# A change to a kernel

A Trainium2 kernel in raw Bass. Each change is traced through the code before it is run; then its result is given, and at the end why.

## The inputs

The reference program's inputs, by name, type and shape:

~~~text
dense_ctx: float32 [512, 16]
ids: int32 [512, 64]
tbl_0: float32 [1000, 16]
tbl_1: float32 [1250, 16]
tbl_2: float32 [125000, 16]
tbl_3: float32 [12500, 16]
tbl_4: float32 [1250, 16]
tbl_5: float32 [1250, 16]
tbl_6: float32 [1250, 16]
tbl_7: float32 [12500, 16]
tbl_8: float32 [125000, 16]
tbl_9: float32 [1000, 16]
tbl_10: float32 [12500, 16]
tbl_11: float32 [1250, 16]
tbl_12: float32 [12500, 16]
tbl_13: float32 [12500, 16]
tbl_14: float32 [125000, 16]
tbl_15: float32 [125000, 16]
tbl_16: float32 [12500, 16]
tbl_17: float32 [1250, 16]
tbl_18: float32 [125000, 16]
tbl_19: float32 [1250, 16]
tbl_20: float32 [1250, 16]
tbl_21: float32 [1000, 16]
tbl_22: float32 [12500, 16]
tbl_23: float32 [125000, 16]
tbl_24: float32 [1250, 16]
tbl_25: float32 [1000, 16]
tbl_26: float32 [12500, 16]
tbl_27: float32 [1000, 16]
tbl_28: float32 [12500, 16]
tbl_29: float32 [12500, 16]
tbl_30: float32 [125000, 16]
tbl_31: float32 [1000, 16]
tbl_32: float32 [12500, 16]
tbl_33: float32 [125000, 16]
tbl_34: float32 [12500, 16]
tbl_35: float32 [1250, 16]
tbl_36: float32 [125000, 16]
tbl_37: float32 [1250, 16]
tbl_38: float32 [12500, 16]
tbl_39: float32 [1000, 16]
tbl_40: float32 [12500, 16]
tbl_41: float32 [1250, 16]
tbl_42: float32 [1000, 16]
tbl_43: float32 [125000, 16]
tbl_44: float32 [125000, 16]
tbl_45: float32 [1000, 16]
tbl_46: float32 [125000, 16]
tbl_47: float32 [1250, 16]
tbl_48: float32 [1250, 16]
tbl_49: float32 [1000, 16]
tbl_50: float32 [1000, 16]
tbl_51: float32 [125000, 16]
tbl_52: float32 [1250, 16]
tbl_53: float32 [1000, 16]
tbl_54: float32 [1000, 16]
tbl_55: float32 [1250, 16]
tbl_56: float32 [125000, 16]
tbl_57: float32 [1000, 16]
tbl_58: float32 [1000, 16]
tbl_59: float32 [1000, 16]
tbl_60: float32 [1000, 16]
tbl_61: float32 [1000, 16]
tbl_62: float32 [1250, 16]
tbl_63: float32 [1250, 16]
W_top1: float32 [400, 512]
b_top1: float32 [512]
W_top2: float32 [512, 256]
b_top2: float32 [256]
W_top3: float32 [256, 1]
L0_rec_W0: float32 [4096, 128]
L0_rec_W1: float32 [8192, 128]
L0_rec_W2: float32 [8192, 128]
~~~

## The kernel

This version passes the check below.

~~~python
from contextlib import ExitStack
import concourse.bass as bass
from concourse import mybir
F32 = mybir.dt.float32
F32R = mybir.dt.float32r
I32 = mybir.dt.int32
U32 = mybir.dt.uint32
ALU = mybir.AluOpType
ACT = mybir.ActivationFunctionType
AX_X = mybir.AxisListType.X
P = 128
FIELDS, DIM, BATCH = 64, 16, 512
NF = 128
CH = 512
SAMPLES = CH // DIM
CHUNKS = BATCH * DIM // CH
PER_BLOCK = P // SAMPLES
BLOCKS = CHUNKS // PER_BLOCK
XA, RB = 8, 16
N_X = FIELDS // XA
N_Y = FIELDS // RB
N_H = NF // RB
PAIR = 2
SUB = CH // P
SUB_B = P // DIM
HALF_B = SUB_B // 2
RING = 4
PROD = 6
HI = 3
RAW_AT = range(8)
LAG = 2
W1_PARTS = 4
W2_I, W2_SLOTS = 4, 2
STEP_F = P // SAMPLES
STEPS = FIELDS // STEP_F
QUARTERS = N_Y
HIDDEN1, HIDDEN2, DENSE = 512, 256, 16
ORDER = [(1, 0), (1, 1), (1, 2), (1, 3), (1, 4), (1, 5), (0, 0), (0, 1), (0, 2), (0, 3), (1, 6), (1, 7)]
def groups_for(order):
    return [(layer, c, a, j) for j, (layer, c) in enumerate(order)
            for a in range(0, N_X if layer else 2 * c + 2, PAIR)]
L0 = groups_for([(0, c) for c in range(N_Y)])
GROUPS = groups_for(ORDER)
GROUPS_LAST = groups_for([x for x in ORDER if x[0]])
L0_AT = [g for g, x in enumerate(GROUPS) if x[0] == 0]
L0_END = L0_AT[-1] + 1
N_G, N_R = len(GROUPS), N_Y + N_H
W0_TILES = [(c, a) for c in range(N_Y) for a in range(2 * c + 2)]
W0_BACK = [(c, a) for c, a in W0_TILES if a < 2 * c]
def quarter(k):
    return slice(k * STEPS // QUARTERS, (k + 1) * STEPS // QUARTERS)
KINDS = [("pool", "dve", "pool", "raw" if c in RAW_AT else "dve") for c in range(N_H)]
def kind_of(group):
    layer, c, a, _ = group
    return KINDS[c][a // PAIR] if layer else "raw"
def places(groups, *kinds):
    return [g for g, x in enumerate(groups) if kind_of(x) in kinds]
def split_places(groups):
    return places(groups, "pool", "dve")
N_SPLIT, N_POOL, N_DVE = (len(places(GROUPS, *k)) for k in (("pool", "dve"), ("pool",), ("dve",)))
W1_SPLIT = {(c, a + i): n for n, (c, a, i) in enumerate(
    (c, a, i) for c in range(N_H) for a in range(0, N_X, PAIR) if KINDS[c][a // PAIR] != "raw" for i in range(PAIR))}
W1_RAW = {(c, a + i): n for n, (c, a, i) in enumerate(
    (c, a, i) for c in range(N_H) for a in range(0, N_X, PAIR) if KINDS[c][a // PAIR] == "raw" for i in range(PAIR))}
XCOL_AT = 0
H2T_AT = 6
G_AT = (9, 13)
F_LOADS = FIELDS // W2_I
F_AT = tuple(16 + 3 * k // 2 for k in range(F_LOADS))
X_LOADS_AT = 5
X_STORE_AT = 38
RHS_LEAD = 8
NEXT_H_AT = L0_END + 4
def first_of(groups, g):
    return g == 0 or groups[g - 1][3] != groups[g][3]
def first_place(groups, j):
    return next(g for g, x in enumerate(groups) if x[3] == j)
def groups_before(t, g):
    return t * N_G + (len(L0) + g)
def rhs_before(t, j):
    return t * N_R + (N_Y + j)
def prod_slot(q, g):
    return (len(L0) + N_G * (q + 1) + g) % PROD
assert PER_BLOCK * N_G % PROD == 0 and N_SPLIT % HI == 0
def back(groups, start, g, depth, *kinds):
    here = places(groups, *kinds)
    ahead = L0 if start else GROUPS
    there = [x - len(ahead) for x in places(ahead, *kinds)]
    every = there + here
    at = every.index(g) - depth
    return every[at] if at >= 0 else None
def side_before(bt, q):
    if q < 0:
        return 0
    return bt * (4 * PER_BLOCK + 1) + (1 + 4 * q)
def build(nc, ins, out):
    with ExitStack() as ctx:
        def sb(name, shape, dt=F32):
            return ctx.enter_context(nc.sbuf_tensor(f"{name}_sb", shape, dt))
        def psum(name, shape):
            return ctx.enter_context(nc.psum_tensor(name, shape, F32))
        def sem(name):
            return ctx.enter_context(nc.semaphore(name))
        x_dram = nc.dram_tensor("x_scratch", [FIELDS, CHUNKS * CH], F32, kind="Internal").ap()
        h1_dram = nc.dram_tensor("h1_scratch", [NF, CHUNKS * CH], F32, kind="Internal").ap()
        ident = sb("ident", [P, P])
        mask = sb("mask", [P, HALF_B])
        w0 = sb("w0", [P, len(W0_TILES), NF])
        w1_raw = sb("w1_raw", [P, len(W1_RAW), NF])
        w1_hi = sb("w1_hi", [P, len(W1_SPLIT), NF], F32R)
        w1_lo = sb("w1_lo", [P, len(W1_SPLIT), NF], F32R)
        w2 = sb("w2", [P, W2_SLOTS, W2_I, NF])
        ids = sb("ids", [P, CHUNKS, STEPS], I32)
        table_rows = sb("table_rows", [P, STEPS], I32)
        rows_now = sb("rows_now", [P, STEPS], I32)
        rows = sb("rows", [P, 2, STEPS, DIM])
        xt = sb("xt", [FIELDS, CH])
        x_tiles = sb("x_tiles", [P, 2, N_X, CH])
        rhs_ring = sb("rhs_ring", [P, RING, CH])
        hi = sb("hi", [P, HI, PAIR, CH], F32R)
        ring_at = -(-nc.sbuf_base // 32) * 32
        sb("prod_space", [P, PROD, PAIR, CH])
        prod = nc.alloc_sbuf_tensor_at("prod_sb", [P, PROD, PAIR, CH], F32, offset=ring_at)
        lo = nc.alloc_sbuf_tensor_at("lo_sb", [P, PROD, PAIR, CH], F32R, offset=ring_at)
        h1 = sb("h1", [NF, CH])
        h2 = sb("h2", [NF, CH])
        h2t = sb("h2t", [P, SUB, NF])
        xcol = sb("xcol", [P, 2, SUB, FIELDS])
        xdiag = sb("xdiag", [P, 2, HALF_B, FIELDS])
        gsum = sb("gsum", [NF, FIELDS, P])
        z = sb("z", [NF, 3, BATCH])
        w0_back = x_tiles[:, 1].rearrange("p a n -> p (a n)")[:, 0:len(W0_BACK) * NF]
        w1_whole = gsum[:].rearrange("p i b -> p (i b)")[:, 0:len(W1_SPLIT) * NF]
        w1_parts = [slice(k * len(W1_SPLIT) * NF // W1_PARTS, (k + 1) * len(W1_SPLIT) * NF // W1_PARTS) for k in range(W1_PARTS)]
        w1_hi_flat = w1_hi[:].rearrange("p k n -> p (k n)")
        w1_lo_flat = w1_lo[:].rearrange("p k n -> p (k n)")
        top = x_tiles[:, 0].rearrange("p a n -> p (a n)")
        wt1 = top[:, 0:4 * HIDDEN1].rearrange("p (k n) -> p k n", k=4)
        wt2 = top[:, 2048:2048 + 4 * HIDDEN2].rearrange("p (k n) -> p k n", k=4)
        wt3 = top[:, 3072:3072 + 2]
        bt1 = top[:, 3080:3084]
        bt2 = top[:, 3088:3090]
        dense = top[0:DENSE, 3584:3584 + BATCH]
        hid1 = x_tiles[:, 1, 0:4, :]
        hid2 = x_tiles[:, 1, 4:6, :]
        y = x_tiles[0:1, 1, 6, :]
        acc = psum("acc", [P, 2, CH])
        rhs = psum("rhs", [P, 2, CH])
        prod_ps = psum("prod_ps", [P, PAIR, CH])
        side = psum("side", [P, 2, CH])
        ids_loaded = sem("ids_loaded")
        consts_loaded = sem("consts_loaded")
        w0_loaded = sem("w0_loaded")
        w0_summed = sem("w0_summed")
        w1_loaded = [sem(f"w1_loaded{k}") for k in range(W1_PARTS)]
        w1_raw_loaded = sem("w1_raw_loaded")
        w1_hi_ready = sem("w1_hi_ready")
        w1_lo_ready = sem("w1_lo_ready")
        w2_loaded = [sem(f"w2_loaded{k}") for k in range(W2_SLOTS)]
        w2_free = sem("w2_free")
        top_loaded = sem("top_loaded")
        rows_known = sem("rows_known")
        first_gathered = [sem(f"first_gathered{k}") for k in range(QUARTERS)]
        rows_gathered = sem("rows_gathered")
        first_stored = [sem(f"first_stored{k}") for k in range(QUARTERS)]
        x_stored = sem("x_stored")
        x_first_loaded = [sem(f"x_first_loaded{k}") for k in range(QUARTERS)]
        xt_loaded = sem("xt_loaded")
        x_loaded = [sem(f"x_loaded{k}") for k in range(2)]
        rhs_loaded = [sem(f"rhs_loaded{k}") for k in range(RING)]
        rhs_ready = sem("rhs_ready")
        prod_ready = sem("prod_ready")
        hi_ready = sem("hi_ready")
        lo_pool_ready = sem("lo_pool_ready")
        lo_dve_ready = sem("lo_dve_ready")
        prod_used = sem("prod_used")
        h1_copied = sem("h1_copied")
        h1_stored = sem("h1_stored")
        h2_copied = sem("h2_copied")
        side_filled = sem("side_filled")
        side_copied = sem("side_copied")
        xdiag_ready = sem("xdiag_ready")
        z_summed = sem("z_summed")
        hid_done = sem("hid_done")
        hid_copied = sem("hid_copied")
        y_stored = sem("y_stored")
        pe_passed = sem("pe_passed")
        pool_passed = sem("pool_passed")
        block = ctx.enter_context(nc.Block())
        def each_chunk(eng, chunk):
            chunk(0, -1, 0)
            with eng.Fori(0, BLOCKS - 1) as bt:
                for q in range(PER_BLOCK):
                    chunk(bt, q, bt * PER_BLOCK + (q + 1))
            for q in range(PER_BLOCK - 1):
                chunk(BLOCKS - 1, q, (BLOCKS - 1) * PER_BLOCK + q + 1)
        def is_last(t):
            return isinstance(t, int) and t == CHUNKS - 1
        def groups_of(t):
            return GROUPS_LAST if is_last(t) else GROUPS
        def gathers(t):
            return not isinstance(t, int) or t + 2 < CHUNKS
        def wait_lo(eng, kind, t, index):
            if kind == "pool":
                eng.wait_ge(lo_pool_ready, t * N_POOL + (index + 1))
            else:
                eng.wait_ge(lo_dve_ready, t * N_DVE + (index + 1))
        @block.sync
        def _(sp):
            def x_tile_rows(a, t):
                src = x_dram[a * XA:(a + 1) * XA, bass.ds(t * CH, CH)]
                return src.unsqueeze(1).to_broadcast([XA, RB, CH])
            def load_x(t, par):
                for a in range(N_X):
                    sp.dma_start(x_tiles[:, par, a, :], x_tile_rows(a, t)).then_inc(x_loaded[par], 16)
            def load_xt(t):
                sp.dma_start(xt[:], x_dram[:, bass.ds(t * CH, CH)]).then_inc(xt_loaded, 16)
            def store_rows(t, slot, steps, stored):
                for f in range(STEP_F):
                    dst = x_dram[STEP_F * steps.start + f:STEP_F * steps.stop:STEP_F, bass.ds(t * CH, CH)]
                    sp.dma_start(dst.rearrange("s (b d) -> b s d", d=DIM),
                                 rows[f * SAMPLES:(f + 1) * SAMPLES, slot, steps, :]).then_inc(stored, 16)
            def load_rhs(slot, src):
                rep = src.unsqueeze(0).to_broadcast([XA, RB, CH])
                sp.dma_start(rhs_ring[:, slot, :], rep).then_inc(rhs_loaded[slot], 16)
            def first_x(k):
                sp.wait_ge(first_stored[k], 16 * STEP_F)
                for a in range(k * N_X // QUARTERS, (k + 1) * N_X // QUARTERS):
                    sp.dma_start(x_tiles[:, 0, a, :], x_tile_rows(a, 0)).then_inc(x_first_loaded[k], 16)
                load_rhs(k % RING, x_dram[k * RB:(k + 1) * RB, 0:CH])
            sp.dma_start(ids[:], ins["ids_steps"]).then_inc(ids_loaded, 16)
            sp.dma_start(table_rows[:], ins["table_rows"]).then_inc(ids_loaded, 16)
            sp.dma_start(w0[:], ins["w0_tiles"]).then_inc(w0_loaded, 16)
            sp.dma_start(w0_back, ins["w0_back"]).then_inc(w0_loaded, 16)
            for k in range(QUARTERS):
                sp.wait_ge(first_gathered[k], 16 * STEPS // QUARTERS)
                store_rows(0, 0, quarter(k), first_stored[k])
                if k:
                    first_x(k - 1)
            first_x(QUARTERS - 1)
            for k, part in enumerate(w1_parts):
                sp.dma_start(w1_whole[:, part], ins["w1_split"][:, part]).then_inc(w1_loaded[k], 16)
            sp.dma_start(w1_raw[:], ins["w1_raw"]).then_inc(w1_raw_loaded, 16)
            load_xt(0)
            sp.dma_start(ident[:], ins["identity"]).then_inc(consts_loaded, 16)
            sp.dma_start(mask[:], ins["sample_mask"]).then_inc(consts_loaded, 16)
            sp.wait_ge(rows_gathered, 16 * STEPS)
            store_rows(1, 1, slice(0, STEPS), x_stored)
            def w2_load(bt, k):
                sp.wait_ge(w2_free, bt * F_LOADS + (k + 1))
                sp.dma_start(w2[:, k % W2_SLOTS], ins["w2_rows"][:, k * W2_I:(k + 1) * W2_I, :]).then_inc(
                    w2_loaded[k % W2_SLOTS], 16)
            def load_place(q, t, j, last=False):
                if not (q < 0 and N_Y + j < RING):
                    sp.wait_ge(rhs_ready, rhs_before(t, j - (RING - 1)))
                layer, c = next((x[0], x[1]) for x in (GROUPS_LAST if last else GROUPS) if x[3] == j)
                source, cols = (h1_dram, bass.ds(t * CH, CH)) if layer else (x_dram, bass.ds(t * CH + CH, CH))
                load_rhs((N_Y + j) % RING, source[c * RB:(c + 1) * RB, cols])
            def first_places(t, q):
                sp.wait_ge(h1_stored, t * 16 + 16)
                for j in range(2):
                    load_place(q, t, j)
            first_places(0, -1)
            def chunk(bt, q, t):
                last = is_last(t)
                w2_done = 0
                for g in range(len(groups_of(t))):
                    if g == X_LOADS_AT:
                        sp.wait_ge(prod_ready, groups_before(t, 0))
                        if q < 0:
                            sp.wait_ge(w0_summed, N_Y - 1)
                        if not last:
                            sp.wait_ge(x_stored, t * (16 * STEP_F) + 16 * STEP_F)
                        if not last:
                            load_x(t + 1, q % 2)
                            sp.wait_ge(side_copied, side_before(bt, q) + 1)
                            load_xt(t + 1)
                        else:
                            for dst, src in (
                                (wt1[:, 0:3, :], ins["W_top1"][0:3 * P, :].rearrange("(k p) n -> p k n", p=P)),
                                (wt1[0:DENSE, 3, :], ins["W_top1"][3 * P:3 * P + DENSE, :]),
                                (wt2, ins["W_top2"].rearrange("(k p) n -> p k n", p=P)),
                                (wt3, ins["w_top3_cols"]), (bt1, ins["b_top1_cols"]),
                                (bt2, ins["b_top2_cols"]), (dense, ins["dense_rows"]),
                            ):
                                sp.dma_start(dst, src).then_inc(top_loaded, 16)
                    for j in range(2, N_H if last else N_R):
                        start = first_place(groups_of(t), j)
                        earliest = 0 if groups_of(t)[start][0] else X_LOADS_AT
                        if g == max(start - RHS_LEAD, earliest):
                            load_place(q, t, j, last)
                    while q == 3 and w2_done < F_LOADS and F_AT[max(w2_done - W2_SLOTS, 0)] < g:
                        w2_load(bt, w2_done)
                        w2_done += 1
                    if g == X_STORE_AT and gathers(t):
                        sp.wait_ge(rows_gathered, t * (16 * STEPS) + 16 * STEPS * 2)
                        store_rows(t + 2, (q + 1) % 2, slice(0, STEPS), x_stored)
                    if g == NEXT_H_AT and not last:
                        first_places(t + 1, (q + 1) % PER_BLOCK)
                for k in range(w2_done, F_LOADS if q == 3 else 0):
                    w2_load(bt, k)
            each_chunk(sp, chunk)
            for k in range(F_LOADS):
                w2_load(BLOCKS - 1, k)
            sp.wait_ge(hid_copied, 7)
            sp.dma_start(out.rearrange("b o -> o b"), y).then_inc(y_stored, 16)
            sp.wait_ge(y_stored, 16)
        @block.gpsimd
        def _(pool):
            def gather(t, slot, k, gathered):
                if k == 0:
                    pool.tensor_tensor(rows_now[:], ids[:, bass.ds(t, 1), :].rearrange("p o s -> p (o s)"),
                                       table_rows[:], ALU.add).then_inc(rows_known, 1)
                    pool.wait_ge(rows_known, t + 1)
                    pool.sem_inc(pool_passed, 1)
                for s in range(STEPS)[quarter(k)]:
                    pool.indirect_dma_start(
                        rows[:, slot, s, :], None, ins["tables"],
                        bass.IndirectOffsetOnAxis(ap=rows_now[:, s:s + 1].bitcast(U32), axis=0),
                    ).then_inc(gathered, 16)
            def diagonal(bt, q, half):
                for s in range(2 * half, 2 * half + 2):
                    src = xcol[:, q % 2, s, :].unsqueeze(1).to_broadcast([P, HALF_B, FIELDS])
                    on = mask[:].unsqueeze(2).to_broadcast([P, HALF_B, FIELDS])
                    pool.tensor_tensor(xdiag[:, s % 2], src, on, ALU.mult).then_inc(xdiag_ready, 1)
            def chunk(bt, q, t):
                groups = groups_of(t)
                before = side_before(bt, q)
                g_uses = before + 2
                for g, x in enumerate(groups):
                    if g == 0 and q >= 0:
                        pool.wait_ge(side_copied, before)
                        diagonal(bt, q, 0)
                    if g == G_AT[0] + 1 and q >= 0:
                        pool.wait_ge(side_filled, g_uses + 1)
                        diagonal(bt, q, 1)
                    if x[0] == 0 and first_of(groups, g) and gathers(t):
                        if x[1] == 0:
                            pool.wait_ge(rows_gathered, t * (16 * STEPS) + 16 * STEPS)
                            if q < 0:
                                for k in range(QUARTERS):
                                    pool.wait_ge(first_stored[k], 16 * STEP_F)
                            else:
                                pool.wait_ge(x_stored, t * (16 * STEP_F))
                        gather(t + 2, (q + 1) % 2, x[1], rows_gathered)
                    if kind_of(x) == "pool":
                        subtract(groups, q, t, g)
            def subtract(groups, q, t, g):
                e, slot = split_places(groups).index(g), prod_slot(q, g)
                pool.wait_ge(hi_ready, t * N_SPLIT + (e + 1))
                pool.tensor_tensor(lo[:, slot], prod[:, slot], hi[:, e % HI].bitcast(F32),
                                   ALU.subtract).then_inc(lo_pool_ready, 1)
            pool.wait_ge(ids_loaded, 32)
            for k in range(QUARTERS):
                gather(0, 0, k, first_gathered[k])
            for k in range(QUARTERS):
                pool.wait_ge(first_gathered[k], 16 * STEPS // QUARTERS)
            for k in range(QUARTERS):
                gather(1, 1, k, rows_gathered)
            pool.wait_ge(consts_loaded, 32)
            each_chunk(pool, chunk)
            pool.wait_ge(side_copied, side_before(BLOCKS - 1, 2) + 4)
            diagonal(BLOCKS - 1, 3, 0)
            pool.wait_ge(side_filled, side_before(BLOCKS - 1, 2) + 4 + 2)
            diagonal(BLOCKS - 1, 3, 1)
        @block.vector
        def _(dve):
            dve.wait_ge(w0_loaded, 32)
            for c in range(1, N_Y):
                there = w0[:, W0_TILES.index((c, 0)):W0_TILES.index((c, 2 * c)), :].rearrange("p t n -> p (t n)")
                at = W0_BACK.index((c, 0)) * NF
                dve.tensor_tensor(there, there, w0_back[:, at:at + 2 * c * NF], ALU.add).then_inc(w0_summed, 1)
            def split_w1(k):
                dve.wait_ge(w1_hi_ready, k + 1)
                dve.tensor_tensor(w1_lo_flat[:, w1_parts[k]], w1_whole[:, w1_parts[k]],
                                  w1_hi_flat[:, w1_parts[k]].bitcast(F32), ALU.subtract).then_inc(w1_lo_ready, 1)
            def operands(par, a, bank):
                return x_tiles[:, par, a:a + PAIR, :], rhs[:, bank:bank + 1, :].to_broadcast([P, PAIR, CH])
            def sum_over_d(layer, src, t):
                dve.tensor_reduce(
                    z[:, layer, bass.ds(t * SAMPLES, SAMPLES)], src[:].rearrange("p (b d) -> p b d", d=DIM),
                    AX_X, ALU.add).then_inc(z_summed, 1)
            for g, (_, c, a, j) in enumerate(L0):
                if first_of(L0, g):
                    dve.wait_ge(rhs_ready, j + 1)
                    dve.wait_ge(x_first_loaded[c], 16 * N_X // QUARTERS)
                if g >= PROD:
                    dve.wait_ge(prod_used, g - (PROD - 1))
                dve.tensor_tensor(prod[:, g % PROD], *operands(0, a, j % 2), ALU.mult).then_inc(prod_ready, 1)
            for k in range(W1_PARTS // 2):
                split_w1(k)
            dve.wait_ge(h1_copied, 1)
            sum_over_d(0, h1, 0)
            for k in range(W1_PARTS // 2, W1_PARTS):
                split_w1(k)
            def product(groups, bt, q, t, g):
                layer, c, a, j = groups[g]
                kind = kind_of(groups[g])
                if first_of(groups, g):
                    dve.wait_ge(rhs_ready, rhs_before(t, j) + 1)
                if layer == 0 and g == L0_AT[0]:
                    dve.wait_ge(x_loaded[q % 2], 16 * N_X if q < 0 else bt * (32 * N_X) + 16 * N_X * (1 + (q + 1) // 2))
                par = (q + 1) % 2 if layer else q % 2
                if kind == "dve":
                    d = places(groups, "dve").index(g)
                    if q >= 0 or d > 0:
                        dve.wait_ge(lo_dve_ready, t * N_DVE + d)
                    dve.tensor_tensor(prod_ps[:], *operands(par, a, j % 2), ALU.mult).then_inc(prod_ready, 1)
                    return
                wait_slot(t, g)
                dve.tensor_tensor(prod[:, prod_slot(q, g)], *operands(par, a, j % 2), ALU.mult).then_inc(prod_ready, 1)
            def wait_slot(t, g):
                dve.wait_ge(prod_used, groups_before(t, g - (PROD - 1)))
            def subtract(groups, q, t, g):
                e = split_places(groups).index(g)
                dve.wait_ge(hi_ready, t * N_SPLIT + (e + 1))
                wait_slot(t, g)
                dve.tensor_tensor(lo[:, prod_slot(q, g)], prod_ps[:], hi[:, e % HI].bitcast(F32),
                                  ALU.subtract).then_inc(lo_dve_ready, 1)
            def chunk(bt, q, t):
                last = is_last(t)
                groups = groups_of(t)
                for g in range(len(groups)):
                    if g == 8 and q >= 0:
                        dve.wait_ge(h2_copied, t)
                        sum_over_d(1, h2, t - 1)
                    if g == L0_END + 3 and not last:
                        dve.wait_ge(h1_copied, t + 2)
                        sum_over_d(0, h1, t + 1)
                    product(groups, bt, q, t, g)
                    if g > 0 and kind_of(groups[g - 1]) == "dve":
                        subtract(groups, q, t, g - 1)
            each_chunk(dve, chunk)
            dve.wait_ge(h2_copied, CHUNKS)
            sum_over_d(1, h2, CHUNKS - 1)
        @block.scalar
        def _(act):
            def copy_rhs(slot, bank, loads, free):
                act.wait_ge(rhs_loaded[slot], loads)
                if free is not None:
                    act.wait_ge(prod_ready, free)
                act.activation(rhs[:, bank, :], rhs_ring[:, slot, :], ACT.Copy).then_inc(rhs_ready, 1)
            def copy_h1(t, bank):
                first = isinstance(t, int) and t == 0
                act.wait_ge(prod_used, len(L0) if first else groups_before(t, L0_END - N_G))
                if not first:
                    act.wait_ge(h1_stored, t * 16)
                    act.wait_ge(z_summed, 1 if isinstance(t, int) and t == 1 else t * 2 - 2)
                act.activation(h1[:], acc[:, bank, :], ACT.Copy).then_inc(h1_copied, 1)
                act.wait_ge(h1_copied, t + 1)
                act.dma_start(h1_dram[:, bass.ds(t * CH, CH)], h1[:]).then_inc(h1_stored, 16)
            def copy_h2(t, bank):
                act.wait_ge(prod_used, groups_before(t + 1, 0) - (len(L0) if is_last(t) else 0))
                act.activation(h2[:], acc[:, bank, :], ACT.Copy).then_inc(h2_copied, 1)
            def copy_h2t(before):
                act.wait_ge(side_filled, before + 1)
                act.activation(h2t[:].rearrange("p s n -> p (s n)"), side[:, 0, :], ACT.Copy).then_inc(side_copied, 1)
            def copy_g(q, use, before):
                act.wait_ge(side_filled, before + 1)
                for m in range(2):
                    for s in range(2):
                        b0 = q * SAMPLES + (2 * use + s) * SUB_B + m * HALF_B
                        done = act.activation(
                            gsum[:, :, b0:b0 + HALF_B].rearrange("p i b -> p b i"),
                            side[:, m, s * 256:(s + 1) * 256].rearrange("p (b i) -> p b i", i=FIELDS), ACT.Copy)
                done.then_inc(side_copied, 1)
            def copy_z3(bt, before):
                act.wait_ge(side_filled, before + 1)
                act.activation(z[:, 2, bass.ds(bt * P, P)], side[:, 0, 0:P], ACT.Copy).then_inc(side_copied, 1)
            def round_hi(groups, q, t, g):
                e = split_places(groups).index(g)
                act.wait_ge(prod_ready, groups_before(t, g) + 1)
                gone = back(groups, q < 0, g, HI, "pool", "dve")
                if gone is not None:
                    act.wait_ge(prod_used, groups_before(t, gone + 1))
                if kind_of(groups[g]) == "dve":
                    src = prod_ps[:]
                else:
                    src = prod[:, prod_slot(q, g)]
                act.activation(hi[:, e % HI], src, ACT.Copy).then_inc(hi_ready, 1)
            def round_w1(k):
                act.wait_ge(w1_loaded[k], 16)
                act.activation(w1_hi_flat[:, w1_parts[k]], w1_whole[:, w1_parts[k]], ACT.Copy).then_inc(w1_hi_ready, 1)
            for c in range(N_Y):
                copy_rhs(c % RING, c % 2, 16, None if c < 2 else sum(1 for x in L0 if x[3] <= c - 2))
            for k in range(W1_PARTS // 2):
                round_w1(k)
            copy_h1(0, 0)
            for k in range(W1_PARTS // 2, W1_PARTS):
                round_w1(k)
            def chunk(bt, q, t):
                last = is_last(t)
                groups = groups_of(t)
                before = side_before(bt, q)
                def copy(j):
                    if j < 2:
                        done = -(N_X // PAIR) if j == 0 else 0
                    else:
                        done = sum(1 for x in groups if x[3] <= j - 2)
                    slot = (N_Y + j) % RING
                    loads = t * (16 * N_R // RING) + 16 * ((N_Y + j) // RING + 1)
                    copy_rhs(slot, j % 2, loads, groups_before(t, done))
                def side_work(g, before):
                    if g == XCOL_AT:
                        if q >= 0:
                            copy_h2(t - 1, q % 2)
                        act.wait_ge(side_filled, before + 1)
                        act.activation(xcol[:, (q + 1) % 2], side[:, 0, 0:SUB * FIELDS].rearrange("p (s f) -> p s f", s=SUB),
                                       ACT.Copy).then_inc(side_copied, 1)
                        before = before + 1
                    if q >= 0 and g == H2T_AT:
                        copy_h2t(before)
                        before = before + 1
                    if q >= 0 and g in G_AT:
                        copy_g(q, G_AT.index(g), before)
                        before = before + 1
                    if g == L0_END and not last:
                        copy_h1(t + 1, q % 2)
                    return before
                for g in range(len(groups)):
                    j = groups[g][3]
                    if first_of(groups, g):
                        if j == 0:
                            copy(0)
                        if j + 1 <= groups[-1][3]:
                            copy(j + 1)
                    if kind_of(groups[g]) != "raw":
                        round_hi(groups, q, t, g)
                    if g >= LAG:
                        before = side_work(g - LAG, before)
                for g in range(len(groups) - LAG, len(groups)):
                    before = side_work(g, before)
                if q == 3:
                    copy_z3(bt, before)
            each_chunk(act, chunk)
            tail = side_before(BLOCKS - 1, 2) + 4
            copy_h2(CHUNKS - 1, (CHUNKS - 1) % 2)
            copy_h2t(tail)
            for use in range(2):
                copy_g(PER_BLOCK - 1, use, tail + 1 + use)
            copy_z3(BLOCKS - 1, tail + 3)
            act.wait_ge(top_loaded, 16 * 7)
            for m in range(4):
                act.wait_ge(hid_done, m + 1)
                act.activation(hid1[:, m, :], rhs[:, m % 2, :], ACT.Relu, bias=bt1[:, m:m + 1]).then_inc(hid_copied, 1)
            for m in range(2):
                act.wait_ge(hid_done, 5 + m)
                act.activation(hid2[:, m, :], acc[:, m, :], ACT.Relu, bias=bt2[:, m:m + 1]).then_inc(hid_copied, 1)
            act.wait_ge(hid_done, 7)
            act.activation(y, side[0:1, 0, :], ACT.Copy).then_inc(hid_copied, 1)
        @block.tensor
        def _(pe):
            def layer0(g, n, slot, bank):
                _, c, a, _ = L0[g]
                pe.wait_ge(prod_ready, n + 1)
                for i in range(PAIR):
                    mm = pe.matmul(acc[:, bank, :], w0[:, W0_TILES.index((c, a + i)), :], prod[:, slot, i, :],
                                   start=g == 0 and i == 0, stop=g == len(L0) - 1 and i == PAIR - 1,
                                   skip_group_check=True)
                mm.then_inc(prod_used, 1)
            def layer1(groups, q, t, g):
                _, c, a, _ = groups[g]
                kind = kind_of(groups[g])
                bank = acc[:, (q + 1) % 2, :]
                first, last = g == 0, g == len(groups) - 1
                if kind == "raw":
                    slot = prod_slot(q, g)
                    pe.wait_ge(prod_ready, groups_before(t, g) + 1)
                    for i in range(PAIR):
                        mm = pe.matmul(bank, w1_raw[:, W1_RAW[c, a + i], :], prod[:, slot, i, :],
                                       start=False, stop=last and i == PAIR - 1, skip_group_check=True)
                    mm.then_inc(prod_used, 1)
                    return
                e = split_places(groups).index(g)
                pe.wait_ge(hi_ready, t * N_SPLIT + (e + 1))
                for i in range(PAIR):
                    w = W1_SPLIT[c, a + i]
                    pe.matmul(bank, w1_hi[:, w, :], hi[:, e % HI, i, :], start=first and i == 0, stop=False,
                              skip_group_check=True)
                    pe.matmul(bank, w1_lo[:, w, :], hi[:, e % HI, i, :], start=False, stop=False,
                              skip_group_check=True)
                wait_lo(pe, kind, t, places(groups, kind).index(g))
                for i in range(PAIR):
                    mm = pe.matmul(bank, w1_hi[:, W1_SPLIT[c, a + i], :], lo[:, prod_slot(q, g), i, :], start=False,
                                   stop=last and i == PAIR - 1, skip_group_check=True)
                mm.then_inc(prod_used, 1)
            def turn_h2(before):
                pe.wait_ge(side_copied, before)
                for s in range(SUB):
                    last = pe.transpose(side[:, 0, s * P:(s + 1) * P], h2[:, s * P:(s + 1) * P], ident[:])
                last.then_inc(side_filled, 1)
            def form_g(bt, q, use, before):
                pe.wait_ge(side_copied, before)
                pe.wait_ge(xdiag_ready, bt * (PER_BLOCK * SUB) + (q * SUB + 2 * use + 2))
                for s in range(2):
                    for m in range(2):
                        half = slice(m * 64, (m + 1) * 64)
                        mm = pe.matmul(side[:, m, s * 256:(s + 1) * 256], h2t[half, 2 * use + s, :],
                                       xdiag[half, s].rearrange("p b i -> p (b i)"),
                                       start=True, stop=True, skip_group_check=True)
                mm.then_inc(side_filled, 1)
            def contract_w2(bt, k, before):
                if k == 0:
                    pe.wait_ge(side_copied, before)
                pe.wait_ge(w2_loaded[k % W2_SLOTS], bt * (16 * F_LOADS // W2_SLOTS) + 16 * (k // W2_SLOTS + 1))
                for i in range(W2_I):
                    mm = pe.matmul(side[:, 0, 0:P], w2[:, k % W2_SLOTS, i, :], gsum[:, k * W2_I + i, :],
                                   start=k == 0 and i == 0, stop=k == F_LOADS - 1 and i == W2_I - 1,
                                   skip_group_check=True)
                mm.then_inc(w2_free, 1)
                if k == F_LOADS - 1:
                    pe.drain().then_inc(side_filled, 1)
            pe.sem_inc(w2_free, W2_SLOTS)
            pe.wait_ge(w0_summed, N_Y - 1)
            for g in range(len(L0)):
                layer0(g, g, g % PROD, 0)
            pe.wait_ge(w1_lo_ready, W1_PARTS)
            pe.wait_ge(w1_raw_loaded, 16)
            pe.wait_ge(consts_loaded, 32)
            def chunk(bt, q, t):
                groups = groups_of(t)
                before = side_before(bt, q)
                loads = 0
                for g, (layer, c, a, j) in enumerate(groups):
                    if g == 0:
                        pe.wait_ge(h1_copied, t + 1)
                    if g == XCOL_AT:
                        if q >= 0:
                            pe.wait_ge(side_copied, before)
                        pe.wait_ge(xt_loaded, t * 16 + 16)
                        pe.sem_inc(pe_passed, 1)
                        for s in range(SUB):
                            mm = pe.transpose(side[:, 0, s * FIELDS:(s + 1) * FIELDS], xt[:, s * P:(s + 1) * P],
                                              ident[0:FIELDS, 0:FIELDS])
                        mm.then_inc(side_filled, 1)
                        before = before + 1
                    if q >= 0 and g == H2T_AT:
                        pe.wait_ge(h2_copied, t)
                        turn_h2(before)
                        before = before + 1
                    if q >= 0 and g in G_AT:
                        form_g(bt, q, G_AT.index(g), before)
                        before = before + 1
                    if q == 3 and g in F_AT:
                        contract_w2(bt, loads, before)
                        loads += 1
                    if layer == 0:
                        layer0(L0_AT.index(g), groups_before(t, g), prod_slot(q, g), q % 2)
                    else:
                        layer1(groups, q, t, g)
            each_chunk(pe, chunk)
            pe.wait_ge(h2_copied, CHUNKS)
            tail = side_before(BLOCKS - 1, 2) + 4
            turn_h2(tail)
            for use in range(2):
                form_g(BLOCKS - 1, PER_BLOCK - 1, use, tail + 1 + use)
            for k in range(F_LOADS):
                contract_w2(BLOCKS - 1, k, tail + 3)
            pe.wait_ge(top_loaded, 16 * 7)
            pe.wait_ge(z_summed, 2 * CHUNKS)
            pe.wait_ge(side_copied, tail + 4)
            for m in range(4):
                if m >= 2:
                    pe.wait_ge(hid_copied, m - 1)
                for k in range(3):
                    pe.matmul(rhs[:, m % 2, :], wt1[:, k, m * P:(m + 1) * P], z[:, k, :], start=k == 0, stop=False)
                pe.matmul(rhs[:, m % 2, :], wt1[0:DENSE, 3, m * P:(m + 1) * P], dense,
                          start=False, stop=True).then_inc(hid_done, 1)
            for m in range(2):
                for k in range(4):
                    pe.wait_ge(hid_copied, k + 1)
                    mm = pe.matmul(acc[:, m, :], wt2[:, k, m * P:(m + 1) * P], hid1[:, k, :], start=k == 0, stop=k == 3)
                mm.then_inc(hid_done, 1)
            for k in range(2):
                pe.wait_ge(hid_copied, 5 + k)
                mm = pe.matmul(side[0:1, 0, :], wt3[:, k:k + 1], hid2[:, k, :], start=k == 0, stop=k == 1)
            mm.then_inc(hid_done, 1)
def kernel(**inputs):
    import numpy as np
    import concourse.bacc as bacc
    from concourse.bass_utils import run_bass_kernel_spmd
    f = {k: np.ascontiguousarray(np.asarray(v)) for k, v in inputs.items()}
    tables = [f[f"tbl_{i}"] for i in range(FIELDS)]
    arrays = {"tables": np.concatenate(tables)}
    first_row = np.cumsum([0] + [len(x) for x in tables[:-1]]).astype(np.int32).reshape(STEPS, STEP_F)
    arrays["table_rows"] = np.ascontiguousarray(np.repeat(first_row.T, SAMPLES, axis=0))
    by_step = f["ids"].reshape(CHUNKS, SAMPLES, STEPS, STEP_F).transpose(3, 1, 0, 2)
    arrays["ids_steps"] = np.ascontiguousarray(by_step.reshape(P, CHUNKS, STEPS))
    for name in ("W_top1", "W_top2"):
        arrays[name] = f[name]
    pairs0 = f["L0_rec_W0"].reshape(FIELDS, FIELDS, NF)
    there, other = [], []
    for c, a in W0_TILES:
        i, j = slice(a * XA, (a + 1) * XA), slice(c * RB, (c + 1) * RB)
        there.append(pairs0[i, j].reshape(P, NF))
        if (c, a) in W0_BACK:
            other.append(pairs0[j, i].transpose(1, 0, 2).reshape(P, NF))
    arrays["w0_tiles"] = np.ascontiguousarray(np.stack(there, 1))
    arrays["w0_back"] = np.ascontiguousarray(np.concatenate(other, 1))
    pairs1 = f["L0_rec_W1"].reshape(N_X, XA, N_H, RB, NF)
    w1_tiles = pairs1.transpose(1, 3, 2, 0, 4).reshape(P, N_H, N_X, NF)
    arrays["w1_split"] = np.ascontiguousarray(np.concatenate([w1_tiles[:, c, a] for c, a in W1_SPLIT], 1))
    arrays["w1_raw"] = np.ascontiguousarray(np.stack([w1_tiles[:, c, a] for c, a in W1_RAW], 1))
    arrays["w2_rows"] = np.ascontiguousarray(f["L0_rec_W2"].reshape(FIELDS, NF, NF).transpose(1, 0, 2))
    arrays["w_top3_cols"] = np.ascontiguousarray(f["W_top3"].reshape(2, P).T)
    arrays["b_top1_cols"] = np.ascontiguousarray(f["b_top1"].reshape(4, P).T)
    arrays["b_top2_cols"] = np.ascontiguousarray(f["b_top2"].reshape(2, P).T)
    arrays["dense_rows"] = np.ascontiguousarray(f["dense_ctx"].T)
    arrays["identity"] = np.eye(P, dtype=np.float32)
    arrays["sample_mask"] = np.ascontiguousarray(np.tile(np.kron(np.eye(HALF_B), np.ones((DIM, 1))), (2, 1)).astype(np.float32))
    nc = bacc.Bacc("TRN2", target_bir_lowering=False, num_devices=1)
    ins = {k: nc.dram_tensor(k, a.shape, mybir.dt.from_np(a.dtype), kind="ExternalInput").ap() for k, a in arrays.items()}
    out = nc.dram_tensor("out", (BATCH, 1), F32, kind="ExternalOutput").ap()
    build(nc, ins, out)
    r = run_bass_kernel_spmd(nc, [arrays], core_ids=[0])
    return r.results[0]["out"]
~~~

## The check

Each version is built for the chip and then run in the instruction-level simulator with its race detector on. The run must end, and the outputs must be finite and agree with the reference within bounds. A version can fail by a data race, a semaphore race, a deadlock, NaN or inf, wrong values, a read of memory that it has not written, or a refusal by the build. The simulator fills memory that was never written with NaN and refuses most reads of bytes that still belong to an earlier tile.

## Change 1, to the kernel above

~~~diff
--- before.py
+++ after.py
@@ -101,7 +101,7 @@
             return ctx.enter_context(nc.psum_tensor(name, shape, F32))
         def sem(name):
             return ctx.enter_context(nc.semaphore(name))
-        x_dram = nc.dram_tensor("x_scratch", [FIELDS, CHUNKS * CH], F32, kind="Internal").ap()
+        x_dram = nc.dram_tensor("x_scratch", [CHUNKS, FIELDS, CH], F32, kind="Internal").ap()
         h1_dram = nc.dram_tensor("h1_scratch", [NF, CHUNKS * CH], F32, kind="Internal").ap()
         ident = sb("ident", [P, P])
         mask = sb("mask", [P, HALF_B])
@@ -205,29 +205,24 @@
                 eng.wait_ge(lo_pool_ready, t * N_POOL + (index + 1))
             else:
                 eng.wait_ge(lo_dve_ready, t * N_DVE + (index + 1))
+        def x_of(t):
+            return x_dram[bass.ds(t, 1)].rearrange("o f n -> (o f) n")
+        def x_tile_rows(a, t):
+            src = x_of(t)[a * XA:(a + 1) * XA, :]
+            return src.unsqueeze(1).to_broadcast([XA, RB, CH])
+        def load_rhs(eng, slot, src):
+            rep = src.unsqueeze(0).to_broadcast([XA, RB, CH])
+            eng.dma_start(rhs_ring[:, slot, :], rep).then_inc(rhs_loaded[slot], 16)
         @block.sync
         def _(sp):
-            def x_tile_rows(a, t):
-                src = x_dram[a * XA:(a + 1) * XA, bass.ds(t * CH, CH)]
-                return src.unsqueeze(1).to_broadcast([XA, RB, CH])
             def load_x(t, par):
                 for a in range(N_X):
                     sp.dma_start(x_tiles[:, par, a, :], x_tile_rows(a, t)).then_inc(x_loaded[par], 16)
             def load_xt(t):
-                sp.dma_start(xt[:], x_dram[:, bass.ds(t * CH, CH)]).then_inc(xt_loaded, 16)
+                sp.dma_start(xt[:], x_of(t)).then_inc(xt_loaded, 16)
             def store_rows(t, slot, steps, stored):
-                for f in range(STEP_F):
-                    dst = x_dram[STEP_F * steps.start + f:STEP_F * steps.stop:STEP_F, bass.ds(t * CH, CH)]
-                    sp.dma_start(dst.rearrange("s (b d) -> b s d", d=DIM),
-                                 rows[f * SAMPLES:(f + 1) * SAMPLES, slot, steps, :]).then_inc(stored, 16)
-            def load_rhs(slot, src):
-                rep = src.unsqueeze(0).to_broadcast([XA, RB, CH])
-                sp.dma_start(rhs_ring[:, slot, :], rep).then_inc(rhs_loaded[slot], 16)
-            def first_x(k):
-                sp.wait_ge(first_stored[k], 16 * STEP_F)
-                for a in range(k * N_X // QUARTERS, (k + 1) * N_X // QUARTERS):
-                    sp.dma_start(x_tiles[:, 0, a, :], x_tile_rows(a, 0)).then_inc(x_first_loaded[k], 16)
-                load_rhs(k % RING, x_dram[k * RB:(k + 1) * RB, 0:CH])
+                dst = x_of(t)[STEP_F * steps.start:STEP_F * steps.stop, :]
+                sp.dma_start(dst.rearrange("(s f) (b d) -> (f b) s d", f=STEP_F, d=DIM), rows[:, slot, steps, :]).then_inc(stored, 16)
             sp.dma_start(ids[:], ins["ids_steps"]).then_inc(ids_loaded, 16)
             sp.dma_start(table_rows[:], ins["table_rows"]).then_inc(ids_loaded, 16)
             sp.dma_start(w0[:], ins["w0_tiles"]).then_inc(w0_loaded, 16)
@@ -235,9 +230,6 @@
             for k in range(QUARTERS):
                 sp.wait_ge(first_gathered[k], 16 * STEPS // QUARTERS)
                 store_rows(0, 0, quarter(k), first_stored[k])
-                if k:
-                    first_x(k - 1)
-            first_x(QUARTERS - 1)
             for k, part in enumerate(w1_parts):
                 sp.dma_start(w1_whole[:, part], ins["w1_split"][:, part]).then_inc(w1_loaded[k], 16)
             sp.dma_start(w1_raw[:], ins["w1_raw"]).then_inc(w1_raw_loaded, 16)
@@ -254,8 +246,8 @@
                 if not (q < 0 and N_Y + j < RING):
                     sp.wait_ge(rhs_ready, rhs_before(t, j - (RING - 1)))
                 layer, c = next((x[0], x[1]) for x in (GROUPS_LAST if last else GROUPS) if x[3] == j)
-                source, cols = (h1_dram, bass.ds(t * CH, CH)) if layer else (x_dram, bass.ds(t * CH + CH, CH))
-                load_rhs((N_Y + j) % RING, source[c * RB:(c + 1) * RB, cols])
+                source = h1_dram[:, bass.ds(t * CH, CH)] if layer else x_of(t + 1)
+                load_rhs(sp, (N_Y + j) % RING, source[c * RB:(c + 1) * RB, :])
             def first_places(t, q):
                 sp.wait_ge(h1_stored, t * 16 + 16)
                 for j in range(2):
@@ -270,7 +262,7 @@
                         if q < 0:
                             sp.wait_ge(w0_summed, N_Y - 1)
                         if not last:
-                            sp.wait_ge(x_stored, t * (16 * STEP_F) + 16 * STEP_F)
+                            sp.wait_ge(x_stored, t * 16 + 16)
                         if not last:
                             load_x(t + 1, q % 2)
                             sp.wait_ge(side_copied, side_before(bt, q) + 1)
@@ -339,9 +331,9 @@
                             pool.wait_ge(rows_gathered, t * (16 * STEPS) + 16 * STEPS)
                             if q < 0:
                                 for k in range(QUARTERS):
-                                    pool.wait_ge(first_stored[k], 16 * STEP_F)
+                                    pool.wait_ge(first_stored[k], 16)
                             else:
-                                pool.wait_ge(x_stored, t * (16 * STEP_F))
+                                pool.wait_ge(x_stored, t * 16)
                         gather(t + 2, (q + 1) % 2, x[1], rows_gathered)
                     if kind_of(x) == "pool":
                         subtract(groups, q, t, g)
@@ -478,10 +470,16 @@
                 else:
                     src = prod[:, prod_slot(q, g)]
                 act.activation(hi[:, e % HI], src, ACT.Copy).then_inc(hi_ready, 1)
+            def first_x(k):
+                act.wait_ge(first_stored[k], 16)
+                for a in range(k * N_X // QUARTERS, (k + 1) * N_X // QUARTERS):
+                    act.dma_start(x_tiles[:, 0, a, :], x_tile_rows(a, 0)).then_inc(x_first_loaded[k], 16)
+                load_rhs(act, k % RING, x_dram[0, k * RB:(k + 1) * RB, :])
             def round_w1(k):
                 act.wait_ge(w1_loaded[k], 16)
                 act.activation(w1_hi_flat[:, w1_parts[k]], w1_whole[:, w1_parts[k]], ACT.Copy).then_inc(w1_hi_ready, 1)
             for c in range(N_Y):
+                first_x(c)
                 copy_rhs(c % RING, c % 2, 16, None if c < 2 else sum(1 for x in L0 if x[3] <= c - 2))
             for k in range(W1_PARTS // 2):
                 round_w1(k)
~~~

### Trace

1. Hunks in order.
 - `x_scratch` becomes `[CHUNKS, FIELDS, CH]`, i.e. [16, 64, 512].
 - `x_tile_rows` and `load_rhs` move to build level, where `x_of` is new, and `load_rhs` takes an engine.
 - `store_rows` turns four DMAs into one.
 - `first_x` leaves the SP program, with its calls.
 - `load_place` picks `x_of(t + 1)`.
 - The `x_stored` and `first_stored` thresholds drop from 16 * STEP_F to 16 per store.
 - ACT gains `first_x`, called before each `copy_rhs` of the start. It touches `x_tiles[:, 0]`, `rhs_ring`, `x_first_loaded` and `rhs_loaded`.

2. Layout of `x_of(t)`. `x_dram[bass.ds(t, 1)].rearrange("o f n -> (o f) n")` has strides (32768, 512, 1) with the first count 1, so it folds to [64, 512] with row stride 512. The same kind of fold over a dynamic size-one slice is already used on `ids`. Readers take rows a*8..a*8+8, c*16..c*16+16, or all 64, and each previously named the same fields at columns t*512. The contents therefore match if the writer agrees.

3. The writer: does one store put each field where four did? STEP_F = 128 // 32 = 4 and STEPS = 16. The destination is `"(s f) (b d) -> (f b) s d"`. Strides are s 2048, f 512, b 16, d 1; f has 4 values and b has 32. Since 32 * 16 = 512, (f b) is one dimension of stride 16 and count 128. Partition f*32 + b, step s goes to field 4s + f, sample b. `by_step` is transposed to (f, sample, chunk, step), so partition f*32 + b holds just that. For quarter k, steps 4k..4k+4 give rows 16k..16k+16. The shapes are [128, 4, 16] at the start and [128, 16, 16] later, on both sides. The source's partition comes from dim 0 alone. At most 128 * 16 runs of 64 bytes over 16 engines is 128 descriptors each, far from a limit. This matches.

4. Counts of the stores. `first_stored[k]` gets one increment of 16. ACT waits 16 and Pool waits 16. `x_stored`: chunk 1's store gives 16, and at t = 0 SP waits `t * 16 + 16` = 16. At t = 1 it waits 32, which needs chunk 2's store, issued at g = 38 of t = 0. At t = 14 it waits 240 = 15 stores (chunks 1..15). Pool at t = 1 waits 16, meaning chunk 1's slot 1 has been read before chunk 3 gathers into slot 1. All agree with the new single DMA.

5. ACT as issuer: can the start deadlock? ACT first waits `first_stored[0]`, which SP issues after `first_gathered[0]`; none of that depends on ACT. `copy_rhs(0)` then waits `rhs_loaded[0]` at 16, its own DMA. For c = 2 the wait is `prod_ready` >= 1, and for c = 3 it is >= 3. DVE reaches product 1 with `x_first_loaded[0]` at 32 (two tiles) and `rhs_ready` at 1; products 2 and 3 need only quarter 1. ACT issued those loads already, so the chain moves. DVE's `prod_used` wait starts at g = 6 and depends on PE with `w0_summed`, which DVE raised earlier. No cycle here.

6. Two issuers now raise `rhs_loaded`: ACT at the start, SP in `load_place`. Can SP's first load to slot 0 fill ACT's wait for 16? For q = -1, j = 0 the test `N_Y + j < RING` is 4 < 4, false, so SP waits `rhs_ready` >= 4 + 0 - 3 = 1. That value comes only after ACT's wait on slot 0 passed and its read ended. The slot is then refilled and `copy` waits 32. The ordering is closed by `sp.wait_ge(rhs_ready, rhs_before(t, j - (RING - 1)))`.

7. `x_tiles[:, 0]` written from ACT: the next writer is `load_x(2, 0)` at t = 1, behind `prod_ready` at `groups_before(1, 0)`. DVE waited `x_first_loaded` for every quarter before those products. Closed.

8. The removed block took waits with it. Old `first_x` held `sp.wait_ge(first_stored[k], 16 * STEP_F)` on SP for k = 0..3. Those waits stood before the w1 loads and before `load_xt(0)`. What on SP now stands in front of `load_xt(0)`? The order is `sp.wait_ge(first_gathered[3], ...)`, `store_rows(0, 0, quarter(3), first_stored[3])`, four w1 part loads, the `w1_raw` load, then `sp.dma_start(xt[:], x_of(t))` for t = 0. None of those later lines waits on anything.

9. Do the bytes overlap? `load_xt(0)` reads all 64 rows of chunk 0 of `x_dram`, and the four stores write rows 0-15, 16-31, 32-47 and 48-63 of the same chunk. The reader's only preceding waits are the `first_gathered` ones, which concern the `rows` tile and say nothing of the stores. ACT and Pool do wait on `first_stored`, but neither signals SP before `load_xt(0)`; SP's next waits, `rows_gathered` and `h1_stored`, come after it.

10. Does the SP queue itself order them? The Trainium skill's page on DMA bandwidth and descriptors says that a later DMA on the same engine and queue may read stale data that an earlier one is writing, and that the completion semaphore is the ordering available. A store is split over up to 16 engines whose rings are independent, so the five weight loads in between give only likely time, no order. This is a read after write in DRAM with no ordering.

11. The later loads of `xt`: `load_xt(t + 1)` sits behind `x_stored` at t*16 + 16 and `side_copied`, so only chunk 0 is exposed. `load_x(1, 1)` and the layer-0 `load_place` for chunk 1 come after the same `x_stored` wait at g = 5, because `earliest` is `X_LOADS_AT`.

12. Weighing. Layout, counts and the ACT startup hold. The removed SP waits on `first_stored` leave `load_xt(0)` unordered with the four stores of chunk 0 into `x_scratch`. A simulator that happens to finish the stores in time would still yield right values, but a race detector that covers DRAM should report the pair. The remaining doubt is whether it treats transfers on one SP queue as ordered. The forecast is a data race on `x_scratch`.

Verdict before the run: it fails with a data race (chance of passing: 14 in 100).

### Result

The version failed with a data race.

~~~text
RaceCondition: Single-core race (core 0)
READ(x_scratch) without proper synchronization with prior op WRITE(x_scratch) that updates first_stored0 to 16, but this READ only waited on first_stored0 >= 0. Both are SDMA packets (numbered per (queue, engine) ring, over the whole run, in the order their producers registered them): prior is packets on HWDGE queue of SP (qSPDynamicHW) engines 0,1,2,3,4,5,6,7,8,9,10,11,12,13,14,15 (#4 on engine 0); current is packets on HWDGE queue of SP (qSPDynamicHW) engines 0,1,2,3,4,5,6,7,8,9,10,11,12,13,14,15 (#13 on engine 0): the two DMAs spray these bytes over their engines differently (or the simulat [cut]
Prior Instruction I-59 :  SP DMACopy wait:S[first_gathered0]>=64 out=[dt.float32@x_scratch_set:[[16, 128], [2048, 4], [1, 16]]] in=[dt.float32@rows_sb_set:[[512, 128], [16, 4], [1, 16]]] queue=qSPDynamicHW mode=Copy oob_is_err=True cce_op=AluOpType.bypass single_packet=False ant_dge_precooked=True  update:S[first_stored0]+=16
Current Instruction I-71 :  SP DMACopy out=[dt.float32@xt_sb_set:[[512, 64], [1, 512]]] in=[dt.float32@x_scratch_set:[[512, 64], [1, 512]]] queue=qSPDynamicHW mode=Copy oob_is_err=True cce_op=AluOpType.bypass single_packet=False ant_dge_precooked=False  update:S[xt_loaded]+=16
~~~

## Trying a fix

Steps 8 to 10 found this. The READ is I-71, `load_xt(0)`; the prior WRITE is I-59, a chunk-0 store raising `first_stored0` to 16, while the read waited only for 0. SP needs waits on all four `first_stored` semaphores before that load.

~~~diff
--- before.py
+++ after.py
@@ -234,4 +234,6 @@
                 sp.dma_start(w1_whole[:, part], ins["w1_split"][:, part]).then_inc(w1_loaded[k], 16)
             sp.dma_start(w1_raw[:], ins["w1_raw"]).then_inc(w1_raw_loaded, 16)
+            for k in range(QUARTERS):
+                sp.wait_ge(first_stored[k], 16)
             load_xt(0)
             sp.dma_start(ident[:], ins["identity"]).then_inc(consts_loaded, 16)
~~~

`load_xt(0)` reads all 64 rows, and the four waits of 16 cover the one DMA that each quarter now issues. Those stores need only `first_gathered`, already waited for on SP, so no cycle forms. ACT's loads have their own waits, and the later loads of chunk 1 follow `x_stored`. The remaining risk is a second fault behind this one, perhaps in the ring slots shared by ACT and SP, though their ordering through `rhs_ready` appears closed. Chance of passing: 90 in 100.

The patched version passed the check.

The run confirms that the patch cures the fault; no chip ran the patched version. The change is kept whole: one store per quarter, and the first `x_tiles` and ring loads on ACT. What is given up is overlap: the `ident` and `mask` loads, which do not read `x_scratch`, now also wait for the stores. The loop and `load_xt(0)` could stand together after those two loads. No run tested fewer than four waits.

## Why change 1 failed

By the Trainium skill's DMA page, two DMAs on one queue are not ordered in completion, so a reader waits for the writer's full semaphore count. In the passing kernel SP's own `first_x` supplied that, with `sp.wait_ge(first_stored[k], 16 * STEP_F)` for k = 0 to 3.

By the same page a chip could read stale `x_scratch` into `xt`. No chip ran this version.

The trace in hindsight. The forecast was right. Step 8 decided it by listing the waits that left SP with `first_x`; step 9 matched the bytes and step 10 supplied the rule.

Step 5 has one false phrase: "products 2 and 3 need only quarter 1". These are c = 1 with a = 0 and a = 2, so they read tiles 0 to 3, which are quarters 0 and 1. DVE had already waited for quarter 0, so the no-cycle finding stands, and the patched version ran to its end.

The result settles step 12's doubt: the detector did not take these two transfers on one SP queue as ordered, and it covers DRAM.

To carry over. When a block of loads moves from one issuing engine to another, list the semaphore waits that leave the old engine's program, and check each later instruction there that reads or overwrites bytes that those waits guarded, in DRAM or on chip; sharing a queue with the DMA that writes them does not order a later read or write after that write.
